# A change to a kernel

A Trainium2 kernel in raw Bass. Each change is traced through the code before it is run; then its result is given, and at the end why.

## The inputs

From the reference program:

~~~python
kernel_name = 'mk_adaln_d1_jaxref_r8_563a82'
_drawn_inputs = setup_inputs
def setup_inputs(seed: int=0):
    np.random.seed(seed)
    _w = jnp.asarray
    def _L0_attn_setup():
        import jax, jax.numpy as jnp
        import numpy as np
        D_HEAD = 64
        MASK_FILL = -1000000.0
        key = jax.random.key(seed)
        ks = jax.random.split(key, 5)
        batch, seq, d_model, n_heads, d_head = (4, 256, 128, 16, D_HEAD)
        bound_qkv = float(np.sqrt(6.0 / (d_model + n_heads * d_head)))
        bound_out = float(np.sqrt(6.0 / (d_head + n_heads * d_model)))
        return {'resid': jax.random.normal(ks[0], (batch, seq, d_model), dtype=jnp.float32), 'W_Q': jax.random.uniform(ks[1], (d_model, n_heads, d_head), jnp.float32, -bound_qkv, bound_qkv), 'W_K': jax.random.uniform(ks[2], (d_model, n_heads, d_head), jnp.float32, -bound_qkv, bound_qkv), 'W_V': jax.random.uniform(ks[3], (d_model, n_heads, d_head), jnp.float32, -bound_qkv, bound_qkv), 'W_out': jax.random.uniform(ks[4], (d_head, n_heads, d_model), jnp.float32, -bound_out, bound_out), 'b_out': jnp.zeros((d_model,), dtype=jnp.float32)}
    _L0_attn_in = _L0_attn_setup()
    def _L0_ffn_setup():
        import jax, jax.numpy as jnp
        import numpy as np
        from jax import lax
        D = 128
        H = 512
        E = 8
        TOPK = 2
        key = jax.random.key(seed)
        ks = jax.random.split(key, 7)
        s = 0.02
        return {'x': jax.random.normal(ks[0], (2, 256, D), dtype=jnp.float32), 'W1': jax.random.normal(ks[1], (E, D, H), dtype=jnp.float32) * s, 'b1': jnp.zeros((E, H), dtype=jnp.float32), 'W2': jax.random.normal(ks[2], (E, H, D), dtype=jnp.float32) * s, 'b2': jnp.zeros((E, D), dtype=jnp.float32), 'Wr': jax.random.normal(ks[3], (D, E), dtype=jnp.float32) * s, 'br': jnp.zeros((E,), dtype=jnp.float32)}
    _L0_ffn_in = _L0_ffn_setup()
    _L0_c = _w((lambda *s: np.random.randn(*s).astype(np.float32) * 0.05)(16, 128))
    _L0_wmod = _w((lambda *s: np.random.randn(*s).astype(np.float32) * 0.05)(128, 6 * 128) * 128 ** (-0.5))
    _d = {'L0_attn_resid': _L0_attn_in['resid'], 'L0_attn_W_Q': _L0_attn_in['W_Q'], 'L0_attn_W_K': _L0_attn_in['W_K'], 'L0_attn_W_V': _L0_attn_in['W_V'], 'L0_attn_W_out': _L0_attn_in['W_out'], 'L0_attn_b_out': _L0_attn_in['b_out'], 'L0_ffn_W1': _L0_ffn_in['W1'], 'L0_ffn_b1': _L0_ffn_in['b1'], 'L0_ffn_W2': _L0_ffn_in['W2'], 'L0_ffn_b2': _L0_ffn_in['b2'], 'L0_ffn_Wr': _L0_ffn_in['Wr'], 'L0_ffn_br': _L0_ffn_in['br'], 'L0_c': _L0_c, 'L0_wmod': _L0_wmod}
    _x0 = _d['L0_attn_resid']
    _d['L0_attn_resid'] = jax.random.normal(jax.random.fold_in(jax.random.key(seed), 1), (16, 512, 128), dtype=_x0.dtype)
    del _x0
    return _d
def setup_inputs(seed=0):
    import zlib
    import numpy as np
    out = dict(_drawn_inputs(seed))
    spreads = {'L0_attn_b_out': (0.0, 0.338),
     'L0_ffn_b1': (0.0, 0.8),
     'L0_ffn_b2': (0.0, 0.487),
     'L0_ffn_br': (0.0, 0.46)}
    factors = {'L0_attn_W_Q': 8.0,
     'L0_attn_W_K': 8.0,
     'L0_attn_W_V': 4.134,
     'L0_attn_W_out': 4.081,
     'L0_ffn_W1': 5.97,
     'L0_ffn_W2': 5.39,
     'L0_ffn_Wr': 3.655}
    for name, (base, spread) in spreads.items():
        noise = np.random.default_rng([zlib.crc32(name.encode()), seed]).standard_normal(out[name].shape)
        drawn = base * np.exp(spread * noise) if base else spread * noise
        out[name] = jnp.asarray(drawn.astype(out[name].dtype))
    for name, factor in factors.items():
        out[name] = (out[name] * factor).astype(out[name].dtype)
    return out
~~~

## The kernel

This version passes the check below. Parts that the changes do not touch are left out, as marked.

~~~python
from contextlib import ExitStack
import concourse.bass as bass
from concourse import mybir
F32 = mybir.dt.float32
F32R = mybir.dt.float32r
ALU = mybir.AluOpType
ACT = mybir.ActivationFunctionType
AX = mybir.AxisListType
ds = bass.ds
P = 128
EPS = 1e-5
NEG = -1e30
BIG = 3e38
GATE_MIN = 0.25
ROW_ORDER = [3, 2, 0, 1]
UNITS = [[3], [2, 0], [1]]
ROW_AT = {3: 0, 2: 512, 0: 896, 1: 1024}
# ... lines 18 to 24 stand in the diff
KEY_AT = {0: 0, 1: 512, 3: 896, 2: 1024}
def masked_at(h, u):
    return (2 + h, 4 + 2 * h, h)[u]
def adaln_moe_kernel(nc, resid, W_Q, W_K, W_V, W_out, b_out, W1, b1, W2, b2, Wr, br, c_in, wmod, out):
    B, S, D = resid.shape
    NH, DH = W_Q.shape[1], W_Q.shape[2]
    E, _, H = W1.shape
    NT = S // P
    NP = NH // 2
    HC = H // P
    QK = NH * DH
    SCALE = float(DH) ** -0.5
    assert D == P and S == 512 and DH == 64 and NP == 8 and E == 8 and HC == 4 and B >= 3
    with ExitStack() as ctx:
        def sb(name, shape, dt=F32, at=ctx):
            return at.enter_context(nc.sbuf_tensor(name, shape, dt))
        def sem(name):
            return ctx.enter_context(nc.semaphore(name))
        banks = ctx.enter_context(nc.psum_tensor("banks", [P, 8, 512], F32))
        q_bank, k_bank = banks[:, 0, :], banks[:, 1, :]
        s_banks = [banks[:, 2 + i, :] for i in range(4)]
        z_bank, g_bank = banks[:, 6, :], banks[:, 7, :]
        T_BANK = [g_bank, s_banks[0], z_bank, g_bank, s_banks[1]]
        S_BANK = [s_banks[0:2], s_banks[2:4], [z_bank, g_bank]]
        x_all = sb("x_all", [P, B * NT, D])
        ident = sb("ident", [P, P])
        mod_cols = sb("mod_cols", [P, 6, B])
        gate_cols = sb("gate_cols", [P, 2, B])
# ... lines 53 to 55 left out
        b2_cols = sb("b2_cols", [P, E])
# ... lines 57 to 64 left out
        def pair(per, b, p):
            return per * NP * b + per * p
# ... lines 67 to 83 left out
        with ExitStack() as pa:
# ... lines 85 to 100 left out
            v_sb = sa("v_sb", [P, NT, QK])
            probs = sa("probs", [P, 2, 2, HEAD_COLS])
        with ExitStack() as pb:
# ... lines 104 to 110 left out
            hidden = sbb("hidden", [P, 2, HC, S])
            hid_lo = sbb("hid_lo", [P, 2, HC, S], F32R)
            hid_hi = sbb("hid_hi", [P, 2, HC, S], F32R)
            w_rows = sbb("w_rows", [P, E, S])
            y_w = sbb("y_w", [P, S])
            acc = sbb("acc", [P, S])
# ... lines 117 to 120 left out
            bo_col = sa("bo_col", [P, 1])
            neg_max = sa("neg_max", [P, 2, 8])
# ... lines 123 to 129 stand in the diff
            b1_rows = zv[0:E * HC, 1152:1152 + P]
            b2_rows = zv[0:E, 1600:1600 + D]
            c_cols = zv[:, 1280:1280 + B]
            e_c = zv[:, 1312:1312 + B]
# ... lines 134 to 141 stand in the diff
            logits = sa("logits", [P, NT, E])
            top = sa("top", [P, NT, E])
# ... lines 144 to 152 left out
            acc_gated = sa("acc_gated", [P, S])
            y_result = sa("y_result", [P, NT, D])
            y_banks = [banks[:, 4, :], banks[:, 5, :]]
            hT_bank, wT_bank, out_bank = banks[:, 6, :], banks[:, 6, :], banks[:, 6, :]
# ... lines 157 to 163 left out
            def raw_of(layer, e):
                return w_raw[:, e, :]
            def expert(b, e):
                return E * b + e
# ... lines 168 to 175 stand in the diff
            r_T_ps, r_full, r_hi, r_lo = (sem(f"r_{n}") for n in ("T_ps", "full", "hi", "lo"))
# ... lines 177 to 179 left out
            w_laid = [sem(f"w_laid_{e}") for e in range(E)]
            r_chain = sem("r_chain")
            hid_ps, hid, hid_hi_act, hid_hi_dve, hid_lo_ok = (
                sem(n) for n in ("hid_ps", "hid", "hid_hi_act", "hid_hi_dve", "hid_lo_ok"))
# ... lines 184 to 189 stand in the diff
            load_mod = sem("load_mod")
# ... lines 191 to 199 left out
            mod_ps = sem("mod_ps")
# ... lines 201 to 206 stand in the diff
            z_ps = sem("z_ps")
# ... lines 208 to 215 left out
            v_done = sem("v_done")
# ... lines 217 to 222 left out
            t_dve = sem("t_dve")
            s_masked = sem("s_masked")
# ... lines 225 to 235 left out
            with nc.Block() as block:
                @block.sync
                def _(sp):
# ... lines 239 to 258 left out
                    def lay_weights(b, first):
# ... lines 260 to 262 left out
                        sp.wait_ge(w_written, 16 * (b + 1))
                        for e in range(E):
                            if not first:
                                sp.wait_ge(y_weighted, expert(b - 1, e) + 1)
                            sp.dma_start(w_rows[:, e, :], w_kept[ds(b, 1), e, :].rearrange("b s -> (b s)").partition_broadcast(P))\
                                .then_inc(w_laid[e], 16)
                    def store(b):
                        sp.wait_ge(y_out, b + 1)
                        sp.dma_start(out[ds(b, 1)].rearrange("b (t p) d -> p (b t) d", p=P), y_result[:, :, :])\
                            .then_inc(stored, 16)
# ... lines 273 to 277 left out
                    def experts(b, first, last):
                        if not first:
                            store(b - 1)
# ... lines 281 to 288 stand in the diff
                        wait_alone(pool, ln_mv, NT * b + NT)
                        pool.tensor_scalar(var_eps[:, :], meanvar[:, :, 1], EPS, 1.0, ALU.add, ALU.mult)\
# ... lines 291 to 293 left out
                    pool.memset(ident[:, :], 0.0).then_inc(pool_zero, 1)
# ... lines 295 to 319 left out
                    def add_expert(b, e):
                        wait_alone(pool, y_weighted, expert(b, e) + 1)
                        if e > 1:
                            wait_alone(pool, y_summed, summed(b, e - 1))
                        pool.tensor_tensor(acc[:, :], acc[:, :], y_w[:, :], ALU.add).then_inc(y_summed, 1)
                    def split_expert(layer, e):
                        hi, lo = w_parts(layer, e)
                        wait_rounded(pool, layer, e)
                        pool.tensor_tensor(lo, raw_of(layer, e), hi.bitcast(F32), ALU.subtract).then_inc(w_split_pool, 1)
# ... lines 329 to 343 left out
                    for e in range(HC, E):
                        split_expert(1, e)
                    def experts(b, first, last):
                        if not first:
                            add_expert(b - 1, E - 1)
# ... lines 349 to 361 stand in the diff
                        pe.matmul(ps, a[0], b[0], start=True, stop=False)
# ... lines 363 to 365 left out
                    def project_q(b, p):
# ... lines 367 to 369 left out
                        cols = slice(p * P, (p + 1) * P)
                        split_product(q_bank, (wq[0][:, cols], wq[1][:, cols]), h_cols).then_inc(qk_ps, 1)
                    def project_k(b, p):
                        if not isinstance(b, int) or b > 0 or p > 0:
                            pe.wait_ge(k_lo, pair(1, b, p))
                        cols = slice(p * P, (p + 1) * P)
                        split_product(k_bank, (wk[0][:, cols], wk[1][:, cols]), h_cols).then_inc(qk_ps, 1)
                    def h_transposes(b):
                        pe.wait_ge(ln_xn, NT * b + NT)
                        for t in range(NT):
                            mm = pe.transpose(s_banks[3][:, t * P:(t + 1) * P], xn[:, t, :], ident[:, :])
                        mm.then_inc(lnT_ps, 1)
# ... lines 382 to 436 left out
                    def values(b, p, n, i):
                        t, half = i % 4, (i // 4) % 2
                        if i == 8:
                            pe.wait_ge(h_rest, b + 2)
                        pe.wait_ge(s_masked, pair(8, b, p) + 8)
                        toks, cols = slice(t * P, (t + 1) * P), slice(half * 512, half * 512 + 512)
                        split_product(s_banks[2 + n], (h_hi[:, toks], h_lo[:, toks]),
                                      (wv[0][:, cols], wv[1][:, cols])).then_inc(v_ps, 1)
# ... lines 445 to 465 left out
                    def router_logits(b, bank=logit_bank):
                        pe.wait_ge(r_full, b + 1)
                        for t in range(NT):
                            mm = pe.matmul(bank[:, t * E:(t + 1) * E], hf[:, t * P:(t + 1) * P],
                                           wr_sb[:, :], start=True, stop=True)
                        mm.then_inc(r_logit_ps, 1)
                    def weights_T(b, bank=wT_bank):
                        pe.wait_ge(r_w, b + 1)
                        pe.transpose(bank[0:NT * E, 0:P], w_now[:, :, :].rearrange("p t e -> p (t e)"), ident[:, :])\
                            .then_inc(r_wT_ps, 1)
                    def first_chunk(b, e, c, begin):
                        if not begin:
                            pe.wait_ge(hid, HC * expert(b, e - 1) + c + 1)
                        cols = slice(c * P, (c + 1) * P)
                        pe.matmul(banks[:, c, :], w1_hi[:, e, cols], h_hi[:, :], start=True, stop=False)
                        pe.matmul(banks[:, c, :], w1_lo[:, e, cols], h_hi[:, :], start=False, stop=False)
                        pe.matmul(banks[:, c, :], w1_hi[:, e, cols], h_lo[:, :], start=False, stop=True)\
                            .then_inc(hid_ps, 1)
# ... lines 484 to 499 left out
                    def sum_T(b):
                        pe.wait_ge(y_gated, b + 1)
                        for t in range(NT):
                            mm = pe.transpose(out_bank[:, t * P:(t + 1) * P], acc_gated[:, t * P:(t + 1) * P],
                                              ident[:, :])
                        mm.then_inc(out_ps, 1)
                    def body(b, first, last):
                        if not first:
                            values(b - 1, NP - 1, 0, 8)
                        for p in range(NP):
                            begin, young = first and p == 0, first and p < 2
                            has_next = not (last and p == NP - 1)
                            prev, prev2, nxt = before(b, p), two_before(b, p), after(b, p)
# ... lines 513 to 517 left out
                            if ready:
                                pe.wait_ge(v_done, 8 * b + ready[-1] + 1)
                            now = chunks(p, first, last)
# ... lines 521 to 528 left out
                            if p == 7:
                                pe.wait_ge(o_half, b + 1)
# ... lines 531 to 548 stand in the diff
                                pe.wait_ge(s_masked, pair(8, b, p) + 8)
                                h_transposes(b + 1)
# ... lines 551 to 582 stand in the diff
                    pe.transpose(g_bank[:, 64:64 + E], b2_rows, ident[0:E, 0:E]).then_inc(b_ps, 1)
                    end = B - 1
                    batches(pe, body)
                    weigh_values(end, NP - 2)
# ... lines 587 to 590 left out
                    first_chunk(0, 0, 0, True)
                    first_chunk(0, 0, 1, True)
# ... lines 593 to 603 stand in the diff
                    project_out(end, 1, pair(8, end, NP))
                    first_chunk(0, 1, 2, False)
                    first_chunk(0, 1, 3, False)
                    attention_T(end, None)
                    def experts(b, first, last):
                        for e in range(E):
# ... lines 610 to 625 left out
                            if not last and e == 3:
                                if not first:
                                    pe.wait_ge(y_out, b)
# ... lines 629 to 631 left out
                            if not last and e == 6:
                                weights_T(b + 1)
                            if first and e == E - 1:
# ... lines 635 to 641 stand in the diff
                        act.wait_ge(lnT_ps, b + 1)
                        if not isinstance(b, int) or b > 0:
                            act.wait_ge(h_rest, b)
                        act.activation(hf[:, :], s_banks[3], ACT.Identity, bias=mod_cols[:, 0, ds(b, 1)],
                                       scale=mod_cols[:, 1, ds(b, 1)]).then_inc(h_full, 1)
                    def round_q(b, p, reused):
                        act.wait_ge(qk_ps, pair(2, b, p) + 1)
                        if reused:
                            act.wait_ge(s_ps, pair(3, b, p) - 3)
                        act.activation(q_hi2[:, p % 2, :], q_bank, ACT.Copy).then_inc(q_hi, 1)
                    def round_k(b, p):
                        act.wait_ge(qk_ps, pair(2, b, p) + 2)
                        act.activation(k_hi2[:, p % 2, :], k_bank, ACT.Copy).then_inc(k_hi, 1)
                    def evac_T(b, p, u, begin):
# ... lines 656 to 658 left out
                        act.activation(probs_T[:, u // 2, 512:1024], T_BANK[u], ACT.Copy).then_inc(t_act, 1)
# ... lines 660 to 668 left out
                    def round_h(b):
# ... lines 670 to 672 left out
                        act.activation(h_hi[:, :], hf[:, :], ACT.Copy).then_inc(h_rounded, 1)
                    def round_z(b, p):
                        act.wait_ge(z_ps, pair(1, b, p) + 1)
                        act.activation(z_hi[:, p, :], z_bank, ACT.Copy).then_inc(z_rounded, 1)
                    def half_out(b):
# ... lines 678 to 680 left out
                        act.activation(o_part[:, :], s_banks[3], ACT.Identity, bias=bo_gated[:, ds(b, 1)],
                                       scale=gate_cols[:, 0, ds(b, 1)]).then_inc(o_half, 1)
                    def values_out(b, n, i):
                        cols = slice((i // 4) % 2 * 512, (i // 4) % 2 * 512 + 512)
                        act.wait_ge(v_ps, 8 * b + i + 1)
# ... lines 686 to 699 stand in the diff
                    round_weights(2)
                    def router_h_evac(b, bank=hT_bank):
# ... lines 702 to 706 left out
                        act.activation(hf[:, :], bank, ACT.Identity, bias=mod_cols[:, 3, ds(b, 1)],
                                       scale=mod_cols[:, 4, ds(b, 1)]).then_inc(r_full, 1)
# ... lines 709 to 711 left out
                    def router_round_h(b):
                        act.wait_ge(r_full, b + 1)
                        if not isinstance(b, int) or b > 0:
                            act.wait_ge(hid_ps, HC * expert(b, 0))
                        else:
                            act.wait_ge(qk_ps, 2 * NP * B)
                        act.activation(h_hi[:, :], hf[:, :], ACT.Copy).then_inc(r_hi, 1)
# ... lines 719 to 723 left out
                    def gate_sum(b):
                        act.wait_ge(y_summed, (E - 1) * (b + 1))
                        if not isinstance(b, int) or b > 0:
                            act.wait_ge(out_ps, b)
                        act.activation(acc_gated[:, :], acc[:, :], ACT.Identity,
                                       scale=gate_cols[:, 1, ds(b, 1)]).then_inc(y_gated, 1)
                    def round_w(layer, e):
                        act.wait_ge(load_expert[layer - 1][e], 16)
                        act.activation(w_parts(layer, e)[0], raw_of(layer, e), ACT.Copy).then_inc(w_hi_ok, 1)
                    def hidden_chunk(b, e, c, young):
                        act.wait_ge(hid_ps, HC * expert(b, e) + c + 1)
                        if not young:
                            act.wait_ge(hid_lo_ok, HC * expert(b, e - 2) + c + 1)
                        act.activation(hidden[:, e % 2, c, :], banks[:, c, :], ACT.Gelu,
                                       bias=b1_cols[:, e * HC + c:e * HC + c + 1]).then_inc(hid, 1)
                    def round_chunk(b, e, c, young):
                        act.wait_ge(hid, HC * expert(b, e) + c + 1)
                        if not young:
                            act.wait_ge(y_ps, expert(b, e - 1))
                        act.activation(hid_hi[:, e % 2, c, :], hidden[:, e % 2, c, :], ACT.Copy).then_inc(hid_hi_act, 1)
                    def body(b, first, last):
                        for p in range(NP):
                            begin = first and p == 0
                            has_next = not (last and p == NP - 1)
                            prev, nxt = before(b, p), after(b, p)
                            now = chunks(p, first, last)
                            exponentials(b, p, 0, 2)
# ... lines 751 to 769 stand in the diff
                            if p == 5 and not last:
                                h_evac(b + 1)
                            if p == 5 and last:
                                router_h_evac(0, s_banks[3])
                            if p == 6 and not last:
                                round_h(b + 1)
# ... lines 776 to 788 stand in the diff
                        round_w(1, e)
                    round_z(B - 1, NP - 2)
# ... lines 791 to 804 left out
                    def experts(b, first, last):
                        for e in range(E):
                            young = first and e < 2
# ... lines 808 to 822 left out
                            hidden_chunk(b, e, 3, young)
                            if e == 1 and not first:
                                gate_sum(b - 1)
# ... lines 826 to 832 stand in the diff
                        dve.wait_ge(x_in, 16 * b + 16)
                        for t in range(NT):
                            dve.bn_stats(stats[:, t, :], x_all[:, ds(b * NT + t, 1), :].rearrange("p a d -> p (a d)"))\
                                .then_inc(ln_stat, 1)
                        for t in range(NT):
                            wait_alone(dve, ln_stat, NT * b + t + 1)
                            dve.bn_aggr(meanvar[:, t, :], stats[:, t, :]).then_inc(ln_mv, 1)
# ... lines 840 to 847 left out
                    def rest_h(b):
                        dve.wait_ge(h_rounded, b + 1)
                        dve.tensor_tensor(h_lo[:, :], hf[:, :], h_hi[:, :].bitcast(F32), ALU.subtract).then_inc(h_rest, 1)
# ... lines 851 to 885 left out
                    def gate_attention(b):
# ... lines 887 to 890 left out
                        dve.scalar_tensor_tensor(out=attn_T[:, :], in0=s_banks[3], scalar=gate_cols[:, 0, ds(b, 1)],
                                                 in1=o_part[:, :], op0=ALU.mult, op1=ALU.add).then_inc(o_gated, 1)
# ... lines 893 to 897 left out
                    done = [0]
                    def link(ins):
                        done[0] += 1
                        ins.then_inc(dve_chain, 1)
                        dve.wait_ge(dve_chain, done[0])
                    def link_alone(ins):
                        done[0] += 1
                        ins.then_inc(dve_chain, 1)
# ... lines 906 to 942 stand in the diff
                    CHAIN = 5 + NT
# ... lines 944 to 948 left out
                    def norm_stats(b):
# ... lines 950 to 952 left out
                        for t in range(NT):
                            dve.bn_stats(stats[:, t, :], tile_of(x_all, b, t)).then_inc(r_stat, 1)
# ... lines 955 to 978 left out
                    def weights(b):
                        dve.wait_ge(r_exp, b + 1)
                        router_link(b, dve.tensor_tensor(kept[:, :, :], expd[:, :, :], chosen[:, :, :], ALU.mult))
                        router_link(b, dve.tensor_reduce(w_sum[:, :], kept[:, :, :], AX.X, ALU.add))
                        router_link(b, dve.reciprocal(w_rsum[:, :], w_sum[:, :]))
                        rsum = w_rsum[:, :].unsqueeze(2).broadcast_to([P, NT, E])
                        dve.tensor_tensor(w_now[:, :, :], kept[:, :, :], rsum, ALU.mult).then_inc(r_w, 1)
                        assert links[0] == CHAIN
                    def split_expert(layer, e):
                        hi, lo = w_parts(layer, e)
                        wait_rounded(dve, layer, e)
                        dve.tensor_tensor(lo, raw_of(layer, e), hi.bitcast(F32), ALU.subtract).then_inc(w_split_dve, 1)
# ... lines 991 to 1002 left out
                    def weigh_expert(b, e, begin):
                        dve.wait_ge(y_ps, expert(b, e) + 1)
                        dve.wait_ge(w_laid[e], 16 * (b + 1))
                        if e == 0 and not begin:
                            dve.wait_ge(y_gated, b)
                        if e > 1:
                            dve.wait_ge(y_summed, (E - 1) * b + e - 1)
                        dve.scalar_tensor_tensor(out=acc[:, :] if e == 0 else y_w[:, :], in0=y_banks[e % 2],
                                                 scalar=b2_cols[:, e:e + 1], in1=w_rows[:, e, :],
                                                 op0=ALU.add, op1=ALU.mult).then_inc(y_weighted, 1)
                    def finish(b, begin):
                        dve.wait_ge(out_ps, b + 1)
                        if not begin:
                            dve.wait_ge(stored, 16 * b)
                        dve.tensor_tensor(y_result[:, :, :], out_bank.rearrange("p (t d) -> p t d", t=NT),
                                          x_all[:, ds(b * NT, NT), :], ALU.add).then_inc(y_out, 1)
                    def body(b, first, last):
                        for p in range(NP):
                            begin = first and p == 0
                            early = first and p < 2
                            prev, nxt = before(b, p), after(b, p)
                            has_next = not (last and p == NP - 1)
# ... lines 1025 to 1028 left out
                            if not begin:
                                invert_sums(*prev)
                            mask_and_max(b, p, 0, 0)
# ... lines 1032 to 1040 stand in the diff
                                norm_stats(0)
                            if p in (3, 4) and last:
# ... lines 1043 to 1049 left out
                            if has_next:
# ... lines 1051 to 1056 stand in the diff
                            if not begin:
                                evac_T(*prev, 2, False)
                                evac_T(*prev, 4, False)
                            if p == 4 and not first:
                                add_attention(b - 1)
                            if p == 6 and not last:
                                rest_h(b + 1)
                            if p == 6 and last:
# ... lines 1065 to 1081 stand in the diff
                    split_expert(2, 0)
                    for c in range(HC):
                        rest_chunk(0, 0, c, True)
                    gate_attention(end)
# ... lines 1086 to 1092 stand in the diff
                                    router_rest_h(b + 1)
                                if first and e == 1 and c == 2:
                                    add_attention(end)
# ... lines 1096 to 1105 left out
                            if e == 2 and not first:
                                finish(b - 1, isinstance(b, int) and b == 1)
                            if not last and e == 4:
                                choose(b + 1)
# ... lines 1110 to 1117 stand in the diff
    import numpy as _np
    import concourse.bacc as _bacc
# ... lines 1120 to 1132 left out
~~~

## The check

Each version is built for the chip and then run in the instruction-level simulator with its race detector on. The run must end, and the outputs must be finite and agree with the reference within bounds. A version can fail by a data race, a semaphore race, a deadlock, NaN or inf, wrong values, a read of memory that it has not written, or a refusal by the build. The simulator fills memory that was never written with NaN and refuses most reads of bytes that still belong to an earlier tile.

## Change 1, to the kernel above

~~~diff
--- before.py
+++ after.py
@@ -18,7 +18,7 @@
 ROW_IN_BANK = {3: 0, 2: 0, 0: 384, 1: 0}
 HEAD_COLS = 1280
 V_CHUNKS = [[1, 2], [3], [], [4, 5], [6], [7], [], [8]]
-V_CHUNKS_FIRST = [[0, 1], [2, 3], [], [4, 5], [6], [7], [], [8]]
+V_CHUNKS_FIRST = [[], [0, 1, 2, 3], [], [4, 5], [6], [7], [], [8]]
 def chunks(p, first, last):
     now = (V_CHUNKS_FIRST if first else V_CHUNKS)[p]
     return [] if last and p == 7 else now
@@ -123,7 +123,7 @@
             denom = sa("denom", [P, 2, 8])
             rdenom = sa("rdenom", [P, 2, 8])
             raw_w = [v_sb[:, i, :] for i in range(3)]
-            raw_wo = v_sb[:, 3, :]
+            raw_wo = hidden[:, 1, 2:4, :].rearrange("p c s -> p (c s)")
             zv = probs[:, 1, :, :].rearrange("p b n -> p (b n)")
             wmod_sb = zv[:, 0:6 * D]
             c_rows = zv[0:B, 1024:1024 + D]
@@ -134,8 +134,8 @@
             e1_c = zv[:, 1344:1344 + B]
             sig_c = zv[:, 1376:1376 + B]
             silu_c = zv[:, 1408:1408 + B]
-            g_sign = [zv[:, 1440:1440 + B], zv[:, 1472:1472 + B]]
-            g_mag = [zv[:, 1504:1504 + B], zv[:, 1536:1536 + B]]
+            g_sign = [hidden[:, 1, 1, 0:B], hidden[:, 1, 1, 32:32 + B]]
+            g_mag = [hidden[:, 1, 1, 64:64 + B], hidden[:, 1, 1, 96:96 + B]]
             flat_w = [tuple(w[:, :] for w in pair_w) for pair_w in (wq, wk, wv)]
             flat_w.append(tuple(w[:, :, :].rearrange("p n d -> p (n d)") for w in wo))
             w_raw = sa("w_raw", [P, E, H])
@@ -168,8 +168,10 @@
             load_expert = [[sem(f"load_w{layer}_{e}") for e in range(E)] for layer in (1, 2)]
             w_hi_ok, w_split_dve, w_split_pool = sem("w_hi_ok"), sem("w_split_dve"), sem("w_split_pool")
             def wait_split(engine, layer, e):
-                done = w_split_dve if e < HC else w_split_pool
-                engine.wait_ge(done, HC * (layer - 1) + e % HC + 1)
+                if layer == 1:
+                    engine.wait_ge(w_split_dve if e < HC else w_split_pool, e % HC + 1)
+                else:
+                    engine.wait_ge(w_split_dve if e < 2 else w_split_pool, HC + 1 + (e if e < 2 else e - 2))
             def wait_rounded(engine, layer, e):
                 engine.wait_ge(w_hi_ok, E * (layer - 1) + e + 1)
             r_stat, r_mv, r_eps, r_rstd, r_xn = (sem(f"r_{n}") for n in ("stat", "mv", "eps", "rstd", "xn"))
@@ -184,6 +186,7 @@
             y_ps, y_weighted, y_summed, y_gated, out_ps = (
                 sem(n) for n in ("y_ps", "y_weighted", "y_summed", "y_gated", "out_ps"))
             y_out, stored = sem("y_out"), sem("stored")
+            half_weighed, half_gated = sem("half_weighed"), sem("half_gated")
             load_c, load_b = sem("load_c"), sem("load_b")
             load_w = [sem(f"load_w_{n}") for n in "qkvo"]
             w_rounded = sem("w_rounded")
@@ -201,6 +204,8 @@
             gates_ok = sem("gates_ok")
             b_ok = sem("b_ok")
             w_split = sem("w_split")
+            first_rounded = sem("first_rounded")
+            first_split = sem("first_split")
             qk_ps = sem("qk_ps")
             s_ps = sem("s_ps")
             t_ps = sem("t_ps")
@@ -281,8 +286,11 @@
                         if not last:
                             lay_weights(b + 1, False)
                     batches(sp, experts)
-                    store(B - 1)
-                    sp.wait_ge(stored, 16 * B)
+                    for half in range(2):
+                        sp.wait_ge(y_out, B + half)
+                        sp.dma_start(out[B - 1, half * 2 * P:(half + 1) * 2 * P].rearrange("(t p) d -> p t d", p=P),
+                                     y_result[:, 2 * half:2 * half + 2, :]).then_inc(stored, 16)
+                    sp.wait_ge(stored, 16 * (B + 1))
                 @block.gpsimd
                 def _(pool):
                     def inv_std(b):
@@ -349,13 +357,14 @@
                         if not last:
                             router_inv_std(b + 1)
                         if first:
+                            split_expert(2, 2)
+                            split_expert(2, 3)
                             pool.wait_ge(oT_ps, B)
                         for e in range(1, E - 1):
                             add_expert(b, e)
-                            if first and 2 <= e < HC + 2:
-                                split_expert(2, e + 2)
+                            if first and e < HC + 1:
+                                split_expert(2, e + 3)
                     batches(pool, experts)
-                    add_expert(B - 1, E - 1)
                 @block.tensor
                 def _(pe):
                     def split_product(ps, a, b):
@@ -531,18 +540,26 @@
                             scores(b, p, 1, begin, young)
                             if not young:
                                 weigh_values(*prev2, (b, p))
-                            if not begin:
+                            if not young:
                                 transposes(*prev, 0, young, (b, p))
+                            if begin:
+                                pe.wait_ge(w_split, 1)
                             if has_next:
                                 project_q(*nxt)
+                            if begin:
+                                pe.wait_ge(w_split, 2)
                             if has_next:
                                 project_k(*nxt)
-                            if first and p < 2:
-                                pe.wait_ge(w_split, 3 + p)
+                            if first and p == 1:
+                                transposes(*prev, 0, young, (b, p))
                             if not begin:
                                 transposes(*prev, 1, young, (b, p))
+                            if first and p == 1:
+                                pe.wait_ge(w_split, 3)
                             if len(now) > 1:
                                 values(b, p, 1, now[0])
+                            if len(now) > 2:
+                                values(b, p, 0, now[1])
                             if p == 4 and not first:
                                 attention_T(b - 1, pair(8, b, p) + 8)
                             if p == 5 and not last:
@@ -551,32 +568,38 @@
                             if p == 5 and last:
                                 pe.wait_ge(s_masked, pair(8, b, p) + 8)
                                 norm_T(0, s_banks[3])
+                            if p == 7 and last:
+                                pe.wait_ge(s_masked, pair(8, b, p) + 8)
+                                router_logits(0, s_banks[2])
                             if not begin:
                                 transposes(*prev, 2, young, (b, p))
                                 transposes(*prev, 3, young, (b, p))
                                 transposes(*prev, 4, young, (b, p))
+                            if len(now) > 2:
+                                pe.wait_ge(v_done, 1)
+                                values(b, p, 1, now[2])
+                                pe.wait_ge(v_done, 2)
                             if now and p < 7:
                                 values(b, p, 0, now[-1])
                             if p == 2 and not first:
                                 project_out(b - 1, 1, pair(8, b, p) + 8)
+                            if first and p == 6:
+                                pe.wait_ge(w_split, 4)
                             if p == 6:
                                 project_out(b, 0, pair(8, b, p) + 8)
-                            if p == 7 and last:
-                                pe.wait_ge(s_masked, pair(8, b, p) + 8)
-                                router_logits(0, s_banks[2])
                     pe.wait_ge(pool_const, 3)
                     pe.wait_ge(load_c, 16)
                     pe.transpose(g_bank[:, 0:B], c_rows, ident[0:B, 0:B]).then_inc(c_ps, 1)
-                    h_transposes(0)
                     pe.wait_ge(silu_ok, 1)
                     pe.wait_ge(load_mod, 16)
                     for j in range(6):
                         mm = pe.matmul(s_banks[0][:, j * B:(j + 1) * B], wmod_sb[:, j * D:(j + 1) * D], silu_c,
                                        start=True, stop=True)
                     mm.then_inc(mod_ps, 1)
-                    pe.wait_ge(w_split, 1)
+                    h_transposes(0)
+                    pe.wait_ge(first_split, 1)
                     project_q(0, 0)
-                    pe.wait_ge(w_split, 2)
+                    pe.wait_ge(first_split, 2)
                     project_k(0, 0)
                     pe.wait_ge(load_b, 32)
                     pe.transpose(g_bank[:, B:B + E * HC], b1_rows, ident[0:E * HC, 0:E * HC])
@@ -593,11 +616,12 @@
                     transposes(end, NP - 1, 2, False)
                     transposes(end, NP - 1, 3, False)
                     transposes(end, NP - 1, 4, False)
-                    weights_T(0, s_banks[2])
                     pe.wait_ge(t_act, pair(2, end, NP - 1) + 1)
                     first_chunk(0, 0, 2, True)
+                    pe.wait_ge(t_dve, pair(3, end, NP - 1) + 3)
+                    first_chunk(0, 0, 3, True)
                     weigh_values(end, NP - 1)
-                    first_chunk(0, 0, 3, True)
+                    weights_T(0, s_banks[2])
                     wait_split(pe, 1, 1)
                     first_chunk(0, 1, 0, False)
                     first_chunk(0, 1, 1, False)
@@ -635,7 +659,12 @@
                                 wait_split(pe, 2, E - 1)
                     batches(pe, experts)
                     second_layer(B - 1, E - 1, False)
-                    sum_T(B - 1)
+                    for t in range(NT):
+                        if t % 2 == 0:
+                            pe.wait_ge(half_gated, t // 2 + 1)
+                        mm = pe.transpose(out_bank[:, t * P:(t + 1) * P], acc_gated[:, t * P:(t + 1) * P], ident[:, :])
+                        if t % 2 == 1:
+                            mm.then_inc(out_ps, 1)
                 @block.scalar
                 def _(act):
                     def h_evac(b):
@@ -686,14 +715,21 @@
                         act.activation(v_sb[:, i % 4, cols], s_banks[2 + n], ACT.Copy).then_inc(v_done, 1)
                     def round_weights(i):
                         (hi, lo), raw, load = flat_w[i], (raw_w + [raw_wo])[i], load_w[i]
+                        begin = P if i < 2 else 0
                         act.wait_ge(load, 32 if i == 3 else 16)
-                        act.activation(hi, raw, ACT.Copy).then_inc(w_rounded, 1)
+                        act.activation(hi[:, begin:QK], raw[:, begin:QK], ACT.Copy).then_inc(w_rounded, 1)
+                    def round_first(i):
+                        (hi, lo), raw = flat_w[i], raw_w[i]
+                        act.wait_ge(load_w[i], 16)
+                        act.activation(hi[:, 0:P], raw[:, 0:P], ACT.Copy).then_inc(first_rounded, 1)
                     act.wait_ge(c_ok, 1)
                     act.activation(e_c, c_cols, ACT.Exp, scale=-1.0).then_inc(exp_c, 1)
-                    round_weights(0)
+                    round_first(0)
                     act.wait_ge(mod_ok, 1)
                     h_evac(0)
                     round_h(0)
+                    round_first(1)
+                    round_weights(0)
                     round_weights(1)
                     round_q(0, 0, False)
                     round_k(0, 0)
@@ -751,19 +787,25 @@
                             exponentials(b, p, 1, 2)
                             exponentials(b, p, 0, 0)
                             exponentials(b, p, 1, 0)
+                            if begin:
+                                round_q(*nxt, False)
+                                round_k(*nxt)
                             exponentials(b, p, 0, 1, [2])
                             if not (first and p < 2):
                                 round_z(*two_before(b, p))
                             exponentials(b, p, 0, 1, [0])
-                            if has_next:
-                                round_q(*nxt, not begin)
-                            if has_next:
+                            if has_next and not begin:
+                                round_q(*nxt, True)
+                            if has_next and not begin:
                                 round_k(*nxt)
                             if not has_next:
                                 round_w(1, 0)
                                 round_w(1, 1)
                             if not begin:
                                 evac_T(*prev, 1, first and p == 1)
+                            if len(now) > 2:
+                                values_out(b, 1, now[0])
+                                values_out(b, 0, now[1])
                             exponentials(b, p, 1, 1, [2])
                             if not begin:
                                 evac_T(*prev, 3, False)
@@ -776,13 +818,13 @@
                             if p == 6 and last:
                                 router_round_h(0)
                             if len(now) > 1:
-                                values_out(b, 1, now[0])
+                                values_out(b, 1, now[-2])
                             if now:
                                 values_out(b, 0, now[-1])
                             exponentials(b, p, 1, 1, [0])
                             if p == 6:
                                 half_out(b)
-                            if begin:
+                            if first and p == 2:
                                 round_weights(3)
                     batches(act, body)
                     for e in range(2, 7):
@@ -826,7 +868,10 @@
                             if e == 5 and not last:
                                 logit_exp(b + 1)
                     batches(act, experts)
-                    gate_sum(B - 1)
+                    act.wait_ge(y_summed, (E - 1) * B - 1)
+                    act.wait_ge(out_ps, B - 1)
+                    act.activation(acc_gated[:, :], acc[:, :], ACT.Identity,
+                                   scale=gate_cols[:, 1, B - 1:B]).then_inc(y_gated, 1)
                 @block.vector
                 def _(dve):
                     def ln_stats(b):
@@ -906,37 +951,46 @@
                         wait_alone(dve, dve_chain, done[0])
                     def split_weights(i):
                         (hi, lo), raw = flat_w[i], (raw_w + [raw_wo])[i]
+                        begin = P if i < 2 else 0
                         dve.wait_ge(w_rounded, i + 1)
-                        dve.tensor_tensor(lo, raw, hi.bitcast(F32), ALU.subtract).then_inc(w_split, 1)
-                    def gates():
-                        for g, j in enumerate((2, 5)):
-                            raw, sign, mag = mod_cols[:, j, :], g_sign[g], g_mag[g]
-                            link_alone(dve.tensor_scalar(sign, raw, 0.0, 2.0, ALU.is_ge, ALU.mult))
-                            link_alone(dve.tensor_scalar(sign, sign, 1.0, None, ALU.subtract))
-                            link_alone(dve.tensor_tensor(mag, raw, sign, ALU.mult))
-                            dve.scalar_tensor_tensor(out=gate_cols[:, g, :], in0=mag, scalar=GATE_MIN, in1=sign,
-                                                     op0=ALU.max, op1=ALU.mult).then_inc(gates_ok, 1)
+                        dve.tensor_tensor(lo[:, begin:QK], raw[:, begin:QK], hi[:, begin:QK].bitcast(F32), ALU.subtract)\
+                            .then_inc(w_split, 1)
+                    def split_first(i):
+                        (hi, lo), raw = flat_w[i], raw_w[i]
+                        dve.wait_ge(first_rounded, i + 1)
+                        dve.tensor_tensor(lo[:, 0:P], raw[:, 0:P], hi[:, 0:P].bitcast(F32), ALU.subtract)\
+                            .then_inc(first_split, 1)
+                    def gate(g):
+                        raw, sign, mag = mod_cols[:, (2, 5)[g], :], g_sign[g], g_mag[g]
+                        link_alone(dve.tensor_scalar(sign, raw, 0.0, 2.0, ALU.is_ge, ALU.mult))
+                        link_alone(dve.tensor_scalar(sign, sign, 1.0, None, ALU.subtract))
+                        link_alone(dve.tensor_tensor(mag, raw, sign, ALU.mult))
+                        dve.scalar_tensor_tensor(out=gate_cols[:, g, :], in0=mag, scalar=GATE_MIN, in1=sign,
+                                                 op0=ALU.max, op1=ALU.mult).then_inc(gates_ok, 1)
+                    def gate_bias():
                         dve.wait_ge(gates_ok, 1)
                         dve.wait_ge(load_kept, 48)
                         link(dve.tensor_scalar(bo_gated[:, :], gate_cols[:, 0, :], bo_col[:, :], None, ALU.mult))
                     dve.wait_ge(c_ps, 1)
                     dve.tensor_copy(c_cols, g_bank[:, 0:B]).then_inc(c_ok, 1)
-                    ln_stats(0)
                     dve.wait_ge(exp_c, 1)
                     link(dve.tensor_scalar(e1_c, e_c, 1.0, None, ALU.add))
                     link(dve.reciprocal(sig_c, e1_c))
                     dve.wait_ge(c_ok, 1)
                     dve.tensor_tensor(silu_c, c_cols, sig_c, ALU.mult).then_inc(silu_ok, 1)
+                    ln_stats(0)
                     ln_apply(0)
                     dve.wait_ge(mod_ps, 1)
                     link(dve.tensor_copy(mod_cols[:, :, :].rearrange("p j b -> p (j b)"), s_banks[0][:, 0:6 * B]))
                     link(dve.tensor_scalar(mod_cols[:, 4, :], mod_cols[:, 4, :], 1.0, None, ALU.add))
                     dve.tensor_scalar(mod_cols[:, 1, :], mod_cols[:, 1, :], 1.0, None, ALU.add).then_inc(mod_ok, 1)
+                    split_first(0)
+                    rest_h(0)
+                    split_first(1)
                     split_weights(0)
-                    rest_h(0)
-                    split_weights(1)
                     rest_q(0, 0)
                     rest_k(0, 0)
+                    split_weights(1)
                     dve.wait_ge(b_ps, 1)
                     dve.tensor_copy(b1_cols[:, :], g_bank[:, B:B + E * HC])
                     dve.tensor_copy(b2_cols[:, :], g_bank[:, 64:64 + E]).then_inc(b_ok, 1)
@@ -1032,9 +1086,6 @@
                             mask_and_max(b, p, 1, 0)
                             mask_and_max(b, p, 0, 1)
                             mask_and_max(b, p, 1, 1)
-                            if begin:
-                                split_weights(2)
-                                gates()
                             if p == 2 and not last:
                                 ln_stats(b + 1)
                             if p == 2 and last:
@@ -1051,6 +1102,8 @@
                                 rest_q(*nxt)
                             if has_next:
                                 rest_k(*nxt)
+                            if begin:
+                                split_weights(2)
                             if not has_next:
                                 split_expert(1, 0)
                                 split_expert(1, 1)
@@ -1065,17 +1118,21 @@
                                 router_rest_h(0)
                             if p == 2 and not first:
                                 gate_attention(b - 1)
-                            if begin:
+                            if first and p == 2:
                                 split_weights(3)
+                            if first and p in (3, 4):
+                                gate(p - 3)
+                            if first and p == 5:
+                                gate_bias()
                     batches(dve, body)
                     end = B - 1
                     invert_sums(end, NP - 1)
                     choose(0, s_banks[2][:, 0:NT * E])
                     evac_T(end, NP - 1, 0, False)
                     rest_z(end, NP - 2)
-                    weights(0)
                     evac_T(end, NP - 1, 2, False)
                     evac_T(end, NP - 1, 4, False)
+                    weights(0)
                     split_expert(1, 2)
                     split_expert(1, 3)
                     rest_z(end, NP - 1)
@@ -1086,7 +1143,7 @@
                     def experts(b, first, last):
                         for e in range(E):
                             young = first and e < 2
-                            if first and 1 <= e < HC:
+                            if first and e == 1:
                                 split_expert(2, e)
                             for c in range(HC):
                                 if e == 7 and c == 1 and not last:
@@ -1110,8 +1167,27 @@
                             if not last and e == 5:
                                 weights(b + 1)
                     batches(dve, experts)
-                    weigh_expert(B - 1, E - 1, False)
-                    finish(B - 1, False)
+                    dve.wait_ge(y_ps, expert(B - 1, E - 1) + 1)
+                    dve.wait_ge(w_laid[E - 1], 16 * B)
+                    dve.wait_ge(y_summed, (E - 1) * B - 1)
+                    for half in range(2):
+                        cols = slice(half * 2 * P, (half + 1) * 2 * P)
+                        dve.scalar_tensor_tensor(out=y_w[:, cols], in0=y_banks[(E - 1) % 2][:, cols],
+                                                 scalar=b2_cols[:, E - 1:E], in1=w_rows[:, E - 1, cols],
+                                                 op0=ALU.add, op1=ALU.mult).then_inc(half_weighed, 1)
+                    dve.wait_ge(y_gated, B)
+                    for half in range(2):
+                        cols = slice(half * 2 * P, (half + 1) * 2 * P)
+                        dve.wait_ge(half_weighed, half + 1)
+                        dve.scalar_tensor_tensor(out=acc_gated[:, cols], in0=y_w[:, cols], scalar=gate_cols[:, 1, B - 1:B],
+                                                 in1=acc_gated[:, cols], op0=ALU.mult, op1=ALU.add).then_inc(half_gated, 1)
+                    dve.wait_ge(stored, 16 * (B - 1))
+                    for half in range(2):
+                        dve.wait_ge(out_ps, B + half)
+                        dve.tensor_tensor(y_result[:, 2 * half:2 * half + 2, :],
+                                          out_bank[:, half * 2 * P:(half + 1) * 2 * P].rearrange("p (t d) -> p t d", t=2),
+                                          x_all[:, (B - 1) * NT + 2 * half:(B - 1) * NT + 2 * half + 2, :], ALU.add)\
+                            .then_inc(y_out, 1)
 _INS = ["L0_attn_resid", "L0_attn_W_Q", "L0_attn_W_K", "L0_attn_W_V", "L0_attn_W_out", "L0_attn_b_out",
         "L0_ffn_W1", "L0_ffn_b1", "L0_ffn_W2", "L0_ffn_b2", "L0_ffn_Wr", "L0_ffn_br", "L0_c", "L0_wmod"]
 def kernel(**inputs):
~~~

### Trace

1. The hunks in order.
- `V_CHUNKS_FIRST`: batch 0 has no value chunks at p=0 and four at p=1 (`v_ps`, `v_done`, `s_banks[2]`, `s_banks[3]`).
- `raw_wo` moves from `v_sb[:, 3, :]` to `hidden[:, 1, 2:4, :]`.
- `g_sign`, `g_mag` move from `zv` to `hidden[:, 1, 1, 0:112]`.
- `wait_split`: new layer-2 counts.
- New semaphores `half_weighed`, `half_gated`, `first_rounded`, `first_split`.
- SP tail: last store in halves (`y_out`, `stored`).
- Pool: layer-2 splits for experts 2..7; last `add_expert` removed.
- PE body: `w_split` waits, transposes, four `values`, `router_logits(0)` moved.
- PE prologue: `h_transposes(0)` after the mod matmuls; `first_split` waits.
- PE epilogue: new `t_dve` wait; `weights_T` later.
- PE tail: transposes in halves into `out_bank` (bank 6).
- ACT: `round_first`, partial `round_weights`, moved `round_q`/`round_k`, `values_out`, `round_weights(3)`; tail gate.
- DVE: `split_first`, `gate`, `gate_bias`, reordered prologue, moved splits, `weights(0)` later, one layer-2 split in `experts`, tail in halves.

2. Weight splitting. `round_first(i)` writes `hi[:, 0:128]`, `round_weights(i)` writes `hi[:, 128:1024]` for i<2; the union is complete, and `lo` likewise. `project_q(0, 0)` reads columns 0:128 after `first_split >= 1`, `project_k(0, 0)` after 2. `project_q(0, 1)` reads 128:256 after `w_split >= 1`, `project_k(0, 1)` after 2. The DVE order of splits is 0, 1, 2 (p=0), 3 (p=2), so `w_split` 3 means V and 4 means W_out. `values` at p=1 follows `pe.wait_ge(w_split, 3)`; `project_out(0, 0)` at p=6 follows 4. `w_rounded` keeps the order 0, 1, 2, 3. Every read is covered.

3. Prologue cycles? PE needs `silu_ok`, which DVE now gives before `ln_stats(0)`. PE gives `mod_ps`, then waits `ln_xn >= 4` from `ln_apply(0)`, which precedes DVE's `mod_ps` wait. ACT: `round_first(0)`, `h_evac(0)`, `round_h(0)`, `round_first(1)`, `round_weights(0)`, `round_weights(1)`, `round_q(0,0)`. DVE: `split_first(0)`, `rest_h(0)`, `split_first(1)`, `split_weights(0)`, `rest_q`, `rest_k`, `split_weights(1)`. Each wait is met by an instruction earlier in the other stream. No cycle in the printed lines.

4. Does `values_out` overwrite raw weights in `v_sb[:, 0:3]` too soon? The first chunk follows `w_split >= 3`, which comes after all raw reads through the waits on 1, 2, 3 and `first_split` 2. `v_sb[:, 3]` no longer holds `raw_wo`, so the late `round_weights(3)` is safe there. `hidden[:, 1, 2:4]` is 1024 contiguous floats per partition. The allocation of `v_sb` and `probs` is freed at the end of `pa` and `hidden` is allocated in `pb`, so `hidden` may alias those bytes. The placement lines (85 to 100, 104 to 110) are left out.

5. Bank reuse at p=1 of batch 0. Chunk 0 goes to `s_banks[3]`, chunk 1 to `s_banks[2]`, chunk 2 to `s_banks[3]` after `v_done >= 1`, chunk 3 to `s_banks[2]` after `v_done >= 2`. ACT copies (n=1, 0), (n=0, 1), (n=1, `now[-2]`=2), (n=0, 3), with `v_ps` 1..4. Banks and counts agree, and ACT's first two copies wait only on matmuls issued before PE's `v_done` waits.

6. Layer-2 splits. DVE: experts 0..3 of layer 1 give 1..4, `split_expert(2, 0)` gives 5, `(2, 1)` gives 6; `wait_split` asks 5+e. Pool: layer 1 experts 4..7 give 1..4, then experts 2, 3 give 5, 6, and e=1..4 splits experts 4..7 for 7..10; `wait_split` asks 5+(e−2), 10 for expert 7. The counts match. Where ACT issues `round_w(2, 2)` and `round_w(2, 3)` is left out.

7. Gates. `gate(0)` at p=3, `gate(1)` at p=4, `gate_bias` at p=5, `half_out(0)` at p=6 reads `bo_gated` and `gate_cols[:, 0]`. `link` waits for the write on DVE; the wait in `half_out` is in lines 678 to 680, left out.

8. PE epilogue. `first_chunk(0, 0, 3)` writes bank 3, which is `s_banks[1]` and `T_BANK[4]`; the new `t_dve >= pair+3` covers the third DVE evacuation. `weights_T(0, s_banks[2])` waits `r_w >= 1`, which follows `choose(0)` on DVE, the reader of that bank. `router_logits(0, s_banks[2])` keeps its `s_masked` wait.

9. Tail counts, B=16. `y_summed` ends at 7·16−1 = 111; ACT and DVE both wait 111. ACT writes `acc_gated` after `out_ps >= 15`, giving `y_gated` 16. DVE overwrites `y_w` after 111, the last Pool read. `acc_gated = y_w·gate + acc·gate` equals the old gated sum. `out_ps` reaches 16 and 17, `y_out` 16 and 17.

10. Tail, bank 6. PE waits `half_gated >= 1`, transposes t=0, 1 into columns 0:256, increments `out_ps` to 16, waits `half_gated >= 2`, transposes t=2, 3 into columns 256:512. DVE issues both `half_gated` instructions, waits `stored >= 240`, waits `out_ps >= 16`, then reads `out_bank[:, 0:256]`. What separates that read from PE's writes of 256:512? The read waits only for 16. PE's second pair waits only for `half_gated >= 2`, which DVE gives before the read; no wait on `y_out` appears. `out_bank` is `banks[:, 6, :]`, one 2 KiB bank, and both accesses span all 128 partitions. The Trainium skill, page "PSUM — Partial Sum Buffer", states that two engines on one bank × quadrant collide even at disjoint columns, and that guarding goes by bank, not by address. The old `finish` read only after all four transposes. This pair is unordered on every schedule.

11. Tail stores. `store(14)` gives `stored` 240. Two half stores then share `stored`, and the only wait is 272, their full sum, so no partial count satisfies it. The second store is issued without a wait on the first, but no wait sits at 256. Half 1 of `y_result` is written while half 0 is stored; the SBUF bytes are disjoint. Bank 6 before the tail: `finish(14)` precedes `half_gated` on DVE, with no completion wait of its own printed on PE, though SP's store waited on `y_out`; the old `sum_T` had only `y_gated`, and lines 610 to 625 are left out.

12. Weighing. The counts, splits and prologue close on printed lines. The placement of `hidden` and the wait in `half_out` are unseen and carry no verdict. The fault that follows from printed lines is step 10: a DVE read of bank 6 columns 0:256 unordered against PE writes to columns 256:512 of the same bank. The forecast is a data race of the PSUM bank kind at the end of the run.

Verdict before the run: it fails with a data race (chance of passing: 22 in 100).

### Result

The version failed with a data race.

~~~text
PsumBankConflict: PSUM bank conflict (core 0): DVE READ(banks) and the earlier PE WRITE(banks) both use PSUM bank 6, partitions 0-31, and nothing orders them: the earlier instruction is PE instruction #11609 and engine DVE is only synchronized with PE instructions through #11607.
Prior Instruction I-4049 :  PE Matmult out=[dt.float32@banks_set+3456:[[4096, 128], [1, 128]]] in=[dt.float32@ident_set:[[128, 128], [1, 128]], dt.float32@acc_gated_set+384:[[512, 128], [1, 128]]] start_tensor_calc=True stop_tensor_calc=True is_transpose=True tile_size=(128, 128) tile_position=(0, 0)  update:S[out_ps]++1
Current Instruction I-7895 : DVE TensorTensor wait:S[out_ps]>=16 out=[dt.float32@y_result_set:[[512, 128], [1, 256]]] in=[dt.float32@banks_set+3072:[[4096, 128], [1, 256]], dt.float32@x_all_set+7680:[[8192, 128], [1, 256]]] op=AluOpType.add  update:S[y_out]++1
~~~

## Trying a fix

Step 10 found this: I-7895 reads from `banks_set+3072`, I-4049 writes t=3 at 3456, both in bank 6; the wait for 16 reaches PE only through #11607. Separate banks keep the halves overlapping: `y_banks[0]`, bank 4, is idle once `y_summed` reaches 111.

~~~diff
--- before.py
+++ after.py
@@ -663,5 +663,6 @@
                         if t % 2 == 0:
                             pe.wait_ge(half_gated, t // 2 + 1)
-                        mm = pe.transpose(out_bank[:, t * P:(t + 1) * P], acc_gated[:, t * P:(t + 1) * P], ident[:, :])
+                        mm = pe.transpose((out_bank, y_banks[0])[t // 2][:, t * P:(t + 1) * P],
+                                          acc_gated[:, t * P:(t + 1) * P], ident[:, :])
                         if t % 2 == 1:
                             mm.then_inc(out_ps, 1)
@@ -1186,5 +1187,6 @@
                         dve.wait_ge(out_ps, B + half)
                         dve.tensor_tensor(y_result[:, 2 * half:2 * half + 2, :],
-                                          out_bank[:, half * 2 * P:(half + 1) * 2 * P].rearrange("p (t d) -> p t d", t=2),
+                                          (out_bank, y_banks[0])[half][:, half * 2 * P:(half + 1) * 2 * P]
+                                          .rearrange("p (t d) -> p t d", t=2),
                                           x_all[:, (B - 1) * NT + 2 * half:(B - 1) * NT + 2 * half + 2, :], ALU.add)\
                             .then_inc(y_out, 1)
~~~

The first read touches bank 6 and the second pair writes bank 4. Expert 6's DVE read of bank 4 precedes that write through `y_weighted`, Pool's `y_summed` 111 and `half_gated`; expert 7 uses bank 5. The second read waits for `out_ps` 17. No count or allocation changes. The fault came in the tail, so little remains to be hidden except the final stores and comparison of values, whose arithmetic agrees. A pass is very likely. Chance of passing: 91 in 100.

The patched version passed the check.

The run confirms that separate banks cure the fault; the patched version was not run on a chip. Both halves of the store and the overlap of DVE's first add with PE's second pair are kept, with no wait added and no part of the change given up. That bank 4 is idle rests partly on `second_layer`, whose lines are left out; DVE's reads of `y_banks[e % 2]` are printed. No other printed place shows the slip.

## Why change 1 failed

The rule comes from the Trainium skill, page "PSUM — Partial Sum Buffer": two engines on one bank × quadrant at the same time collide even at disjoint columns. Before the change `sum_T` raised `out_ps` only on its fourth transpose, so `finish` could not read earlier. On a chip an overlap would, by that page, raise `PSUM_COLLISION` and mostly return wrong data (not run).

The trace in hindsight. Step 10 decided it, and it holds. Steps 4, 6 and 7 rested on left-out lines: the placement of `hidden`, ACT's `round_w(2, 2)` and `round_w(2, 3)`, and the wait in `half_out`. The end of step 11, on the earlier use of bank 6, also pointed to left-out lines. The patched version leaves those lines and the shared `stored` semaphore unchanged and passed, so the simulator check found no fault in them. The trace named no second fault.

To carry over. When a PSUM write and its evacuation are split into halves to overlap PE with DVE, check which bank each half lies in: each access to a half must be ordered, before or after, against every access by another engine to the same bank × quadrant, disjoint columns included.
